# Reordering of the start-up rounds (pairs -2 to 1) of the hand-pipelined tower on all four compute engines

A Trainium2 kernel in raw Bass, reviewed for correctness before it was run.

## The reference

~~~python
import numpy as np
import jax
import jax.numpy as jnp
def _softmax(x, axis=-1):
    return jax.nn.softmax(x, axis=axis)
def _gelu(x):
    return jax.nn.gelu(x, approximate=True)
def _silu(x):
    return jax.nn.silu(x)
def _sigmoid(x):
    return jax.nn.sigmoid(x)
def _layernorm(x, axis=-1, eps=1e-05):
    m = jnp.mean(x, axis=axis, keepdims=True)
    v = jnp.var(x, axis=axis, keepdims=True)
    return (x - m) / jnp.sqrt(v + eps)
def _scatter_add(tgt, idx, src, axis=0):
    return tgt.at[idx].add(src)
def _segment_sum(src, seg, n):
    return jax.ops.segment_sum(src, seg, n)
kernel_name = 'mk_lm_tower_d1_tok_ids1024_r4_e623d8'
def setup_inputs(seed: int=0):
    np.random.seed(seed)
    _w = jnp.asarray
    def _rec_inputs():
        import jax
        import jax.numpy as jnp
        _rk = jax.random.key(seed)
        x = jax.random.randint(jax.random.fold_in(_rk, 1), (16, 128), 0, 30521, jnp.int32)
        mask_BS_i1_0 = jnp.where(jnp.ones((16, 128), dtype=bool), 1, 0).astype(jnp.int32)
        return (x, mask_BS_i1_0)
    x, mask_BS_i1_0 = _rec_inputs()
    def _L0_tok_setup():
        import jax, jax.numpy as jnp
        import numpy as np
        EPS = 1e-05
        key = jax.random.key(seed)
        ks = jax.random.split(key, 5)
        B, S, V, H, P, T = (32, 128, 30522, 256, 128, 2)
        input_ids = jax.random.randint(ks[0], (B, S), 0, V)
        token_type_ids = jax.random.randint(ks[1], (B, S), 0, T)
        token_W = jax.random.normal(ks[2], (V, H), dtype=jnp.float32)
        pos_W = jax.random.normal(ks[3], (P, H), dtype=jnp.float32)
        type_W = jax.random.normal(ks[4], (T, H), dtype=jnp.float32)
        ln_w = jnp.ones((H,), dtype=jnp.float32)
        ln_b = jnp.zeros((H,), dtype=jnp.float32)
        return {'input_ids': input_ids, 'token_type_ids': token_type_ids, 'token_W': token_W, 'pos_W': pos_W, 'type_W': type_W, 'ln_w': ln_w, 'ln_b': ln_b}
    _L0_tok_all = _L0_tok_setup()
    _L0_tok_in = {k: v for k, v in _L0_tok_all.items() if k in ('token_W', 'pos_W', 'type_W', 'ln_w', 'ln_b')}
    del _L0_tok_all
    def _L0_attn_setup():
        import jax, jax.numpy as jnp
        import numpy as np
        D_MODEL = 256
        N_HEADS = 16
        HEAD_D = D_MODEL // N_HEADS
        B, T = (4, 1024)
        ROPE_BASE = 10000.0
        def _rope(x):
            Bx, Tx, Dx = x.shape
            half = Dx // 2
            inv_freq = 1.0 / ROPE_BASE ** (jnp.arange(half, dtype=jnp.float32) / half)
            ang = jnp.arange(Tx, dtype=jnp.float32)[:, None] * inv_freq[None, :]
            cos, sin = (jnp.cos(ang), jnp.sin(ang))
            x1 = x[..., 0::2]
            x2 = x[..., 1::2]
            r1 = x1 * cos - x2 * sin
            r2 = x1 * sin + x2 * cos
            out = jnp.stack([r1, r2], axis=-1).reshape(Bx, Tx, Dx)
            return out
        key = jax.random.key(seed)
        k_x, k_q, k_k, k_v = jax.random.split(key, 4)
        x = jax.random.normal(k_x, (B, T, D_MODEL), dtype=jnp.float32)
        bound = np.sqrt(6.0 / (HEAD_D * N_HEADS))
        shp = (HEAD_D, HEAD_D, N_HEADS)
        w_q = jax.random.uniform(k_q, shp, jnp.float32, -bound, bound)
        w_k = jax.random.uniform(k_k, shp, jnp.float32, -bound, bound)
        w_v = jax.random.uniform(k_v, shp, jnp.float32, -bound, bound)
        return {'x': x, 'w_q': w_q, 'w_k': w_k, 'w_v': w_v}
    _L0_attn_all = _L0_attn_setup()
    _L0_attn_in = {k: v for k, v in _L0_attn_all.items() if k in ('w_q', 'w_k', 'w_v')}
    del _L0_attn_all
    def _L0_ffn_setup():
        import jax, jax.numpy as jnp
        import numpy as np
        B, S, DIM = (4, 1024, 256)
        BASE_COUPLING = 0.1
        NUM_CYCLES = 3
        def _gelu(x):
            return jax.nn.gelu(x, approximate=False)
        def _coupling_net(h, w1, b1, w2, b2, w3, b3, w4, b4):
            h = _gelu(h @ w1 + b1)
            h = _gelu(h @ w2 + b2)
            h = _gelu(h @ w3 + b3)
            return jax.nn.sigmoid(h @ w4 + b4)
        def _global_net(h, w1, b1, w2, b2, w3, b3):
            h = _gelu(h @ w1 + b1)
            h = _gelu(h @ w2 + b2)
            return jax.nn.sigmoid(h @ w3 + b3)
        def _twist(x):
            o_r, o_i, p_r, p_i = jnp.split(x, 4, axis=-1)
            return jnp.concatenate([p_r, -p_i, -o_r, o_i], axis=-1)
        key = jax.random.key(seed)
        ks = jax.random.split(key, 9)
        d = DIM
        def w(k, fan_in, fan_out):
            return jax.random.normal(k, (fan_in, fan_out), dtype=jnp.float32) / np.sqrt(fan_in).astype(np.float32)
        inp = {'x': jax.random.normal(ks[0], (B, S, d), dtype=jnp.float32)}
        cn_dims = [(d, d), (d, d // 2), (d // 2, d // 4), (d // 4, 1)]
        for i, (a, b) in enumerate(cn_dims):
            inp[f'cn_w{i + 1}'] = w(ks[1 + i], a, b)
            inp[f'cn_b{i + 1}'] = jnp.zeros((b,), dtype=jnp.float32)
        gc_dims = [(d, d // 2), (d // 2, d // 4), (d // 4, 1)]
        for i, (a, b) in enumerate(gc_dims):
            inp[f'gc_w{i + 1}'] = w(ks[5 + i], a, b)
            inp[f'gc_b{i + 1}'] = jnp.zeros((b,), dtype=jnp.float32)
        inp['adaptive_range'] = jnp.full((1,), 0.2, dtype=jnp.float32)
        return inp
    _L0_ffn_all = _L0_ffn_setup()
    _L0_ffn_in = {k: v for k, v in _L0_ffn_all.items() if k in ('cn_w1', 'cn_b1', 'cn_w2', 'cn_b2', 'cn_w3', 'cn_b3', 'cn_w4', 'cn_b4', 'gc_w1', 'gc_b1', 'gc_w2', 'gc_b2', 'gc_w3', 'gc_b3', 'adaptive_range')}
    del _L0_ffn_all
    return {'x': x, 'mask_BS_i1_0': mask_BS_i1_0, 'L0_tok_token_W': _L0_tok_in['token_W'], 'L0_tok_pos_W': _L0_tok_in['pos_W'], 'L0_tok_type_W': _L0_tok_in['type_W'], 'L0_tok_ln_w': _L0_tok_in['ln_w'], 'L0_tok_ln_b': _L0_tok_in['ln_b'], 'L0_attn_w_q': _L0_attn_in['w_q'], 'L0_attn_w_k': _L0_attn_in['w_k'], 'L0_attn_w_v': _L0_attn_in['w_v'], 'L0_ffn_cn_w1': _L0_ffn_in['cn_w1'], 'L0_ffn_cn_b1': _L0_ffn_in['cn_b1'], 'L0_ffn_cn_w2': _L0_ffn_in['cn_w2'], 'L0_ffn_cn_b2': _L0_ffn_in['cn_b2'], 'L0_ffn_cn_w3': _L0_ffn_in['cn_w3'], 'L0_ffn_cn_b3': _L0_ffn_in['cn_b3'], 'L0_ffn_cn_w4': _L0_ffn_in['cn_w4'], 'L0_ffn_cn_b4': _L0_ffn_in['cn_b4'], 'L0_ffn_gc_w1': _L0_ffn_in['gc_w1'], 'L0_ffn_gc_b1': _L0_ffn_in['gc_b1'], 'L0_ffn_gc_w2': _L0_ffn_in['gc_w2'], 'L0_ffn_gc_b2': _L0_ffn_in['gc_b2'], 'L0_ffn_gc_w3': _L0_ffn_in['gc_w3'], 'L0_ffn_gc_b3': _L0_ffn_in['gc_b3'], 'L0_ffn_adaptive_range': _L0_ffn_in['adaptive_range']}
def reference(x, mask_BS_i1_0, L0_tok_token_W, L0_tok_pos_W, L0_tok_type_W, L0_tok_ln_w, L0_tok_ln_b, L0_attn_w_q, L0_attn_w_k, L0_attn_w_v, L0_ffn_cn_w1, L0_ffn_cn_b1, L0_ffn_cn_w2, L0_ffn_cn_b2, L0_ffn_cn_w3, L0_ffn_cn_b3, L0_ffn_cn_w4, L0_ffn_cn_b4, L0_ffn_gc_w1, L0_ffn_gc_b1, L0_ffn_gc_w2, L0_ffn_gc_b2, L0_ffn_gc_w3, L0_ffn_gc_b3, L0_ffn_adaptive_range):
    import jax
    import jax.numpy as jnp
    def _L0_tok_ref(input_ids, token_type_ids, token_W, pos_W, type_W, ln_w, ln_b):
        import jax, jax.numpy as jnp
        import numpy as np
        EPS = 1e-05
        S = input_ids.shape[-1]
        te = token_W[input_ids]
        tte = type_W[token_type_ids]
        pe = pos_W[:S][None, :, :]
        e = te + tte + pe
        mean = jax.lax.stop_gradient(jnp.mean(e, axis=-1, keepdims=True))
        var = jax.lax.stop_gradient(jnp.var(e, axis=-1, keepdims=True))
        normalized = (e - mean) / jnp.sqrt(var + EPS)
        return normalized * ln_w + ln_b
    def _L0_attn_ref(x, w_q, w_k, w_v):
        import jax, jax.numpy as jnp
        import numpy as np
        D_MODEL = 256
        N_HEADS = 16
        HEAD_D = D_MODEL // N_HEADS
        B, T = (4, 1024)
        ROPE_BASE = 10000.0
        def _rope(x):
            Bx, Tx, Dx = x.shape
            half = Dx // 2
            inv_freq = 1.0 / ROPE_BASE ** (jnp.arange(half, dtype=jnp.float32) / half)
            ang = jnp.arange(Tx, dtype=jnp.float32)[:, None] * inv_freq[None, :]
            cos, sin = (jnp.cos(ang), jnp.sin(ang))
            x1 = x[..., 0::2]
            x2 = x[..., 1::2]
            r1 = x1 * cos - x2 * sin
            r2 = x1 * sin + x2 * cos
            out = jnp.stack([r1, r2], axis=-1).reshape(Bx, Tx, Dx)
            return out
        Bx, Tx, Dx = x.shape
        d = Dx // N_HEADS
        xh = x.reshape(Bx, Tx, d, N_HEADS)
        q = jnp.einsum('btqh,qdh->btdh', xh, w_q).reshape(Bx, Tx, Dx)
        k = jnp.einsum('btkh,kdh->btdh', xh, w_k).reshape(Bx, Tx, Dx)
        v = jnp.einsum('btvh,vdh->btdh', xh, w_v).reshape(Bx, Tx, Dx)
        q = _rope(q)
        k = _rope(k)
        gamma = 1.0 / jnp.sqrt(jnp.float32(Dx))
        scores = jnp.einsum('bqd,bkd->bqk', q, k) * gamma
        causal = jnp.tril(jnp.ones((Tx, Tx), dtype=bool))
        scores = jnp.where(causal[None], scores, -jnp.inf)
        attn = jax.nn.softmax(scores, axis=-1)
        y = jnp.einsum('bqt,btd->bqd', attn, v)
        return y
    def _L0_ffn_ref(x, cn_w1, cn_b1, cn_w2, cn_b2, cn_w3, cn_b3, cn_w4, cn_b4, gc_w1, gc_b1, gc_w2, gc_b2, gc_w3, gc_b3, adaptive_range):
        import jax, jax.numpy as jnp
        import numpy as np
        B, S, DIM = (4, 1024, 256)
        BASE_COUPLING = 0.1
        NUM_CYCLES = 3
        def _gelu(x):
            return jax.nn.gelu(x, approximate=False)
        def _coupling_net(h, w1, b1, w2, b2, w3, b3, w4, b4):
            h = _gelu(h @ w1 + b1)
            h = _gelu(h @ w2 + b2)
            h = _gelu(h @ w3 + b3)
            return jax.nn.sigmoid(h @ w4 + b4)
        def _global_net(h, w1, b1, w2, b2, w3, b3):
            h = _gelu(h @ w1 + b1)
            h = _gelu(h @ w2 + b2)
            return jax.nn.sigmoid(h @ w3 + b3)
        def _twist(x):
            o_r, o_i, p_r, p_i = jnp.split(x, 4, axis=-1)
            return jnp.concatenate([p_r, -p_i, -o_r, o_i], axis=-1)
        global_context = x.mean(axis=1, keepdims=True)
        gf = _global_net(global_context, gc_w1, gc_b1, gc_w2, gc_b2, gc_w3, gc_b3)
        out = x
        for _ in range(NUM_CYCLES):
            tf = _coupling_net(out, cn_w1, cn_b1, cn_w2, cn_b2, cn_w3, cn_b3, cn_w4, cn_b4)
            combined = 0.7 * gf + 0.3 * tf
            coupling = BASE_COUPLING + adaptive_range * (combined - 0.5) * 2.0
            out = out + coupling * _twist(out)
        return out
    h = _L0_tok_ref(x, mask_BS_i1_0, L0_tok_token_W, L0_tok_pos_W, L0_tok_type_W, L0_tok_ln_w, L0_tok_ln_b)
    h = h + _L0_attn_ref(_layernorm(h, axis=-1), L0_attn_w_q, L0_attn_w_k, L0_attn_w_v)
    h = h + _L0_ffn_ref(_layernorm(h, axis=-1), L0_ffn_cn_w1, L0_ffn_cn_b1, L0_ffn_cn_w2, L0_ffn_cn_b2, L0_ffn_cn_w3, L0_ffn_cn_b3, L0_ffn_cn_w4, L0_ffn_cn_b4, L0_ffn_gc_w1, L0_ffn_gc_b1, L0_ffn_gc_w2, L0_ffn_gc_b2, L0_ffn_gc_w3, L0_ffn_gc_b3, L0_ffn_adaptive_range)
    return h
_drawn_inputs = setup_inputs
def setup_inputs(seed=0):
    import zlib
    import numpy as np
    out = dict(_drawn_inputs(seed))
    spreads = {'L0_tok_ln_w': (1.0, 0.2),
     'L0_tok_ln_b': (0.0, 0.1),
     'L0_ffn_cn_b1': (0.0, 2.0),
     'L0_ffn_cn_b2': (0.0, 2.0),
     'L0_ffn_cn_b3': (0.0, 2.0),
     'L0_ffn_gc_b1': (0.0, 0.8),
     'L0_ffn_gc_b2': (0.0, 0.8)}
    factors = {'L0_attn_w_q': 8.0,
     'L0_attn_w_k': 8.0,
     'L0_ffn_cn_w1': 6.94,
     'L0_ffn_cn_w2': 5.918,
     'L0_ffn_cn_w3': 7.518,
     'L0_ffn_cn_w4': 6.514,
     'L0_ffn_gc_w1': 8.0,
     'L0_ffn_gc_w2': 8.0,
     'L0_ffn_gc_w3': 6.698}
    for name, (base, spread) in spreads.items():
        noise = np.random.default_rng([zlib.crc32(name.encode()), seed]).standard_normal(out[name].shape)
        drawn = base * np.exp(spread * noise) if base else spread * noise
        out[name] = jnp.asarray(drawn.astype(out[name].dtype))
    for name, factor in factors.items():
        out[name] = (out[name] * factor).astype(out[name].dtype)
    return out
~~~

## The kernel before

This version passed the check below.

Parts that the change does not touch are left out, as marked.

~~~python
from contextlib import ExitStack
import numpy as np
import concourse.bass as bass
from concourse import mybir
ALU = mybir.AluOpType
ACT = mybir.ActivationFunctionType
F32 = mybir.dt.float32
I32 = mybir.dt.int32
AX = mybir.AxisListType
P = 128
NB = 16
D = 256
H = 16
HD = D // H
PAIRS = NB // 2
GROUPS = NB // 4
NG = 4 * P
CYCLES = 3
EPS = 1e-5
BASE_COUPLING = 0.1
SCORE_SCALE = 1.0 / 16.0
MASKED = -1e30
FIRST_PAIRS = 5
C_IDENT, C_COS, C_SIN, C_MASK, C_HEAD, C_SIGN = 0, P, 2 * P, 3 * P, 4 * P, 4 * P + H // 2
C_END = C_SIGN + 1
# ... lines 26 to 31 left out
F_END = F_AR + 1
F_SCALE, F_BIAS, F_BETA, F_NBETA = range(4)
def tower(nc, ids, emb, consts, attn_w, ffn_w, token_w, out):
    ctx = ExitStack()
    with ctx:
        def sb(name, shape, dt=F32):
            return ctx.enter_context(nc.sbuf_tensor(name, shape, dt))
        def sem(name):
            return ctx.enter_context(nc.semaphore(name))
# ... lines 41 to 61 left out
        st_e = sb("st_e", [P, 2, 6]); mv_e = sb("mv_e", [P, 2, 2]); ve_e = sb("ve_e", [P, 2]); nm_e = sb("nm_e", [P, 2])
        rs_e = sb("rs_e", [P, 2]); nb_e = sb("nb_e", [P, 2])
        st_a = sb("st_a", [P, 2, 6]); mv_a = sb("mv_a", [P, 2, 2]); ve_a = sb("ve_a", [P, 2]); nm_a = sb("nm_a", [P, 2])
        rs_a = sb("rs_a", [P, 2]); nb_a = sb("nb_a", [P, 2])
        st_f = sb("st_f", [P, 2, 6]); mv_f = sb("mv_f", [P, 2, 2]); ve_f = sb("ve_f", [P, 2]); nm_f = sb("nm_f", [P, 2])
        xn = sb("xn", [P, 2, 2, P])
        xT = sb("xT", [P, 2, 2, P])
        tcos = sb("tcos", [P, 2, 2, 2, P])
        tsin = sb("tsin", [P, 2, 2, 2, P])
        rot = sb("rot", [P, 2, 2, 2, P])
        v_sb = sb("v_sb", [P, 2, D])
        sc = sb("sc", [P, 2, P])
        nmax = sb("nmax", [P, 2])
        prob = sb("prob", [P, 2, P])
        psum_row = sb("psum_row", [P, 2])
# ... lines 77 to 99 left out
        banks = [ctx.enter_context(nc.psum_tensor(f"bank{i}", [P, 512], F32)) for i in range(8)]
# ... lines 101 to 103 left out
        v_ps = banks[3][:, :].rearrange("p (j a i) -> p j a i", j=2, a=2)
        s_ps = banks[4][:, 0:2 * P].rearrange("p (j t) -> p j t", j=2)
        pt_ps = banks[4][:, 2 * P:4 * P].rearrange("p (j t) -> p j t", j=2)
        y_ps = banks[6][:, :].rearrange("p (j d) -> p j d", j=2)
# ... lines 108 to 116 left out
        sin_b = con[:, C_SIN:C_SIN + P].unsqueeze(1).broadcast_to([P, 4, P])
        mask = con[:, C_MASK:C_MASK + P]
        lnw = emb_sb[:, E_LNW:E_LNW + D]
        lnb = emb_sb[:, E_LNB:E_LNB + D]
        w1 = fw[:, F_W1:F_W1 + 2 * D].rearrange("p (k n) -> p k n", k=2)
# ... lines 122 to 124 left out
        gw2 = fw[:, F_G2:F_G2 + 64]
        def w_attn(m, par):
            return wqkv[:, 2 * m + par, :, :].rearrange("p d i -> p (d i)")
        ids_in = sem("ids_in"); emb_in = sem("emb_in"); ln_in = sem("ln_in"); con_in = sem("con_in")
        aw_in = sem("aw_in"); fw_in = sem("fw_in"); out_done = sem("out_done")
# ... lines 130 to 133 left out
        wqkv_ready = sem("wqkv_ready"); ffn_ready = sem("ffn_ready"); half_ready = sem("half_ready")
        e_stats = sem("e_stats"); e_mv = sem("e_mv"); e_var = sem("e_var"); e_rstd = sem("e_rstd")
        e_norm = sem("e_norm"); e_scaled = sem("e_scaled"); h0_ready = sem("h0_ready")
        a_stats = sem("a_stats"); a_mv = sem("a_mv"); a_var = sem("a_var"); a_rstd = sem("a_rstd")
        xn_ready = sem("xn_ready")
        xn_turned = sem("xn_turned"); xT_ready = sem("xT_ready")
        q_ready = sem("q_ready"); k_ready = sem("k_ready")
        q_parts = sem("q_parts"); k_parts = sem("k_parts"); rot_ready = sem("rot_ready")
        scored = sem("scored"); sc_ready = sem("sc_ready"); prob_ready = sem("prob_ready")
        prob_turned = sem("prob_turned"); probT_ready = sem("probT_ready")
        v_made = sem("v_made"); v_ready = sem("v_ready"); y_made = sem("y_made")
        rinv_ready = sem("rinv_ready"); h1_ready = sem("h1_ready")
# ... lines 146 to 159 left out
        def at_least(eng, s, v):
            if not (isinstance(v, int) and v <= 0):
                eng.wait_ge(s, v)
        def wait_alone(eng, s, v):
            if isinstance(v, int):
                return at_least(eng, s, v)
            v = eng.to_reg(v)
            eng.wait_ge(con_in, 16)
            eng.wait_ge(s, v)
        def phases(eng, body):
            body(-2, "D")
            body(-1, "DE")
            body(0, "DEX")
            body(1, "DEXA")
            body(2, "DEXAF")
            with eng.Fori(3, PAIRS - 2) as i:
                body(i, "DEXAF")
            body(PAIRS - 2, "EXAF")
            body(PAIRS - 1, "XAF")
            body(PAIRS, "AF")
        def row_of(b):
            return h[:, bass.ds(b, 1), :].rearrange("p o d -> p (o d)")
        block = ctx.enter_context(nc.Block())
        @block.sync
        def _(sp):
            sp.dma_start(ids_sb[:, :], ids).then_inc(ids_in, 16)
            sp.dma_start(emb_sb[:, 0:E_LNW], emb[:, 0:E_LNW]).then_inc(emb_in, 16)
            sp.dma_start(emb_sb[:, E_LNW:5 * D], emb[:, E_LNW:5 * D]).then_inc(ln_in, 16)
            sp.dma_start(con[:, :], consts).then_inc(con_in, 16)
            sp.dma_start(aw[:, :, :], attn_w).then_inc(aw_in, 16)
            sp.dma_start(fw[:, :], ffn_w).then_inc(fw_in, 16)
            for g in range(GROUPS):
                sp.wait_ge(h_out, 8 * (g + 1))
                sp.dma_start(out[4 * g:4 * g + 4].rearrange("b t d -> t b d"),
                             h[:, 4 * g:4 * g + 4, :]).then_inc(out_done, 16)
            sp.wait_ge(out_done, 16 * GROUPS)
        @block.gpsimd
        def _(pool):
            def gather(b):
                pool.wait_ge(prefilled, b + 1)
                pool.indirect_dma_start(
                    out=h[:, b, :], out_offset=None, in_=token_w,
                    in_offset=bass.IndirectOffsetOnAxis(ap=ids_sb[:, b:b + 1], axis=0),
                    compute_op=ALU.add,
                ).then_inc(rows_in[b] if b < 2 * FIRST_PAIRS else rest_in, 16)
            pool.wait_ge(ids_in, 16)
            pool.wait_ge(ln_in, 16)
            for b in range(4):
                gather(b)
            later = iter(range(4, NB))
            def gather_more(i):
                if isinstance(i, int) and i < 3:
                    for _, b in zip(range(1), later):
                        gather(b)
            def rstd(out_r, out_b, ve, nm, done, ready):
                pool.tensor_tensor(out_r, ve[:, :], neg_half[:, :], ALU.pow).then_inc(ready, 1)
                pool.wait_ge(ready, done + 1)
                pool.tensor_tensor(out_b, nm[:, :], out_r, ALU.mult).then_inc(ready, 1)
            def attention_rstd(i):
                pool.wait_ge(a_var, 2 * (i + 2))
                at_least(pool, xn_ready, 2 * (i + 1))
                rstd(rs_a[:, :], nb_a[:, :], ve_a, nm_a, 2 * (i + 1), a_rstd)
                gather_more(i)
            def embedding_rstd(i):
                pool.wait_ge(e_var, 2 * (i + 3))
                at_least(pool, e_norm, 2 * (i + 2))
                rstd(rs_e[:, :], nb_e[:, :], ve_e, nm_e, 2 * (i + 2), e_rstd)
                gather_more(i)
            def body(i, what):
                first_pairs = isinstance(i, int) and i <= 0
                if "D" in what and not first_pairs:
                    embedding_rstd(i)
                if "E" in what and first_pairs and i == 0:
                    attention_rstd(i)
                if "X" in what:
                    for m, parts in enumerate((q_parts, k_parts)):
                        pool.wait_ge(parts, i + 1)
                        if m == 0:
                            at_least(pool, scored, i)
                        pool.tensor_tensor(rot[:, m, 0], tcos[:, m, 0], tsin[:, m, 1], ALU.subtract).then_inc(rot_ready, 1)
                        pool.tensor_tensor(rot[:, m, 1], tcos[:, m, 1], tsin[:, m, 0], ALU.add).then_inc(rot_ready, 1)
                if "D" in what and first_pairs:
                    embedding_rstd(i)
                if "E" in what and not (first_pairs and i == 0):
                    attention_rstd(i)
                if "D" in what:
                    for j in range(2):
                        row = row_of(2 * i + 4 + j)
                        pool.wait_ge(e_norm, 2 * (i + 2) + j + 1)
                        pool.tensor_tensor(row, row, lnw, ALU.mult).then_inc(e_scaled, 1)
                    gather_more(i)
                if "A" in what:
                    pool.wait_ge(f_var, 2 * i)
                    cols = bass.ds(2 * i - 2, 2)
                    rstd(x2r[:, cols], x2nm[:, cols], ve_f, nm_f, 2 * (i - 1), f_rstd)
            phases(pool, body)
            pool.wait_ge(f_rstd, 2 * PAIRS)
            for b in range(NB):
                pool.tensor_scalar(xf[:, b, :], h[:, b, :], x2r[:, b:b + 1], x2nm[:, b:b + 1],
                                   ALU.mult, ALU.add).then_inc(xf_ready, 1)
            for n in range(GROUPS):
                c = cpl[:, n % 2].rearrange("p j t -> p (j t)")
                cols = slice(n * NG, (n + 1) * NG)
                pool.wait_ge(cpl_ready, n + 1)
                at_least(pool, tw_new, n)
                pool.tensor_tensor(ut[:, 0, :], pre[:, 0, cols], c, ALU.mult).then_inc(ut_ready, 1)
                pool.wait_ge(ut1_ready, n + 1)
                pool.wait_ge(up_ready, n + 1)
                pool.wait_ge(ut_ready, n + 1)
                pool.tensor_tensor(tw[:, :, cols], tw[:, :, cols], ut[:, :, :], ALU.subtract).then_inc(tw_new, 1)
            steps = [0]
# ... lines 271 to 279 left out
            step(pool.tensor_scalar(ccol[:, 0:2, :], tcol[:, 0:2, :], ar03[:, :], 1.0, ALU.mult, ALU.mult))
            step(pool.tensor_tensor(ccol[:, 0:2, :], ccol[:, 0:2, :], both, ALU.add))
            step(pool.tensor_tensor(c12[:, :], c1, c2, ALU.mult), wait=False)
            step(pool.tensor_tensor(fix[:, F_BETA, :], c1, c2, ALU.add))
            step(pool.tensor_scalar(slope[:, F_BETA, :], c12[:, :], -1.0, 1.0, ALU.mult, ALU.add), wait=False)
            step(pool.tensor_scalar(fix[:, F_NBETA, :], fix[:, F_BETA, :], -1.0, 1.0, ALU.mult, ALU.mult))
            a2col = slope[:, F_BETA, :]
# ... lines 287 to 290 left out
            step(pool.tensor_tensor(slope[:, F_BIAS, :], fix[:, F_NBETA, :], x2nm[:, :], ALU.mult))
            pool.tensor_scalar(fix[:, F_SCALE, :], fix[:, F_SCALE, :], 1.0, 1.0, ALU.add, ALU.mult).then_inc(factors_ready, 1)
            for g in range(GROUPS):
                pool.wait_ge(ab_ready, g + 1)
                for b in range(4 * g + 2, 4 * g + 4):
                    pool.tensor_scalar(h[:, b, :], h[:, b, :], fac[:, g % 2, F_SCALE, b % 4:b % 4 + 1],
                                       fac[:, g % 2, F_BIAS, b % 4:b % 4 + 1],
                                       ALU.mult, ALU.add).then_inc(mixed_by_pool, 1)
        @block.tensor
        def _(pe):
            pe.wait_ge(con_in, 16)
            def turn_second_input(i):
                pe.wait_ge(x2_ready, 2 * (i - 1))
                if not isinstance(i, int) or i < PAIRS:
                    pe.wait_ge(xT_ready, i + 1)
                else:
                    pe.wait_ge(x2T_ready, i - 2)
                for j in range(2):
                    for a in range(2):
                        mm = pe.transpose(tr_ps[:, j, a, :], x2[:, j, a * P:(a + 1) * P], ident)
                mm.then_inc(x2_turned, 1)
            def layer1(i, w, ps, left, made):
                at_least(pe, left, i - 2)
                for m in range(2):
                    for k in range(2):
                        mm = pe.matmul(ps[:, m, :], w[:, k, m * P:(m + 1) * P],
                                       x2T[:, k, :, :].rearrange("p j t -> p (j t)"),
                                       start=(k == 0), stop=(k == 1))
                mm.then_inc(made, 1)
            def body(i, what):
                if "X" in what:
                    pe.wait_ge(xn_ready, 2 * (i + 1))
                    at_least(pe, x2T_ready, i - 2)
                    for j in range(2):
                        for par in range(2):
                            mm = pe.transpose(tr_ps[:, j, par, :], xn[:, j, par, :], ident)
                    mm.then_inc(xn_turned, 1)
                if "A" in what:
                    pe.wait_ge(rot_ready, 4 * i)
                    at_least(pe, probT_ready, i - 1)
                    for j in range(2):
                        for par in range(2):
                            mm = pe.matmul(s_ps[:, j, :], rot[:, 0, par, j, :], rot[:, 1, par, j, :],
                                           start=(par == 0), stop=(par == 1))
                    mm.then_inc(scored, 1)
                if "X" in what:
                    pe.wait_ge(xT_ready, i + 1)
                    if isinstance(i, int) and i == 0:
                        pe.wait_ge(wqkv_ready, 1)
                    for m, (ps, used, made) in enumerate(((q_ps, q_parts, q_ready), (k_ps, k_parts, k_ready))):
                        at_least(pe, used, i)
                        for par in range(2):
                            mm = pe.matmul(ps[:, par, :], w_attn(m, par),
                                           xT[:, par, :, :].rearrange("p j t -> p (j t)"),
                                           start=True, stop=True)
                        mm.then_inc(made, 1)
                if "F" in what:
                    turn_second_input(i)
                if "A" in what:
                    pe.wait_ge(prob_ready, 2 * i)
                    for j in range(2):
                        mm = pe.transpose(pt_ps[:, j, :], prob[:, j, :], ident)
                    mm.then_inc(prob_turned, 1)
                if "X" in what:
                    at_least(pe, v_ready, i)
                    for j in range(2):
                        for par in range(2):
                            mm = pe.matmul(v_ps[:, j, par, :], xT[:, par, j, :], w_attn(2, par),
                                           start=True, stop=True)
                    mm.then_inc(v_made, 1)
                if "A" in what:
                    pe.wait_ge(probT_ready, i)
                    pe.wait_ge(v_ready, i)
                    at_least(pe, h1_ready, 2 * (i - 1))
                    for j in range(2):
                        mm = pe.matmul(y_ps[:, j, :], probT[:, j, :], v_sb[:, j, :], start=True, stop=True)
                    mm.then_inc(y_made, 1)
                if "F" in what:
                    pe.wait_ge(x2T_ready, i - 1)
                    if isinstance(i, int) and i == 2 or not isinstance(i, int):
                        pe.wait_ge(ffn_ready, 4)
                    layer1(i, w1, pre_ps, pre_out, pre_made)
# ... lines 373 to 375 left out
            def layer2(n):
                pe.wait_ge(a1_ready, n + 1)
                at_least(pe, a2_ready, n - 1)
                for k in range(2):
                    mm = pe.matmul(l2_ps[n % 2][:, :], w2[:, k, :], a1[:, n % 2, k, :],
                                   start=(k == 0), stop=(k == 1))
                mm.then_inc(l2_made, 1)
            def layer3(n):
                pe.wait_ge(a2_ready, n + 1)
                at_least(pe, a3_ready, n - 1)
                pe.matmul(l3_ps[n % 2][0:64, :], w3, a2[:, n % 2, :], start=True, stop=True).then_inc(l3_made, 1)
            def layer4(n):
# ... lines 388 to 399 left out
                for j in range(4):
                    mm = pe.matmul(zcol_ps[n % 2][:, j:j + 1], a3[:, n % 2, j * P:(j + 1) * P],
                                   fw[0:64, F_W4:F_W4 + 1], start=True, stop=True)
                mm.then_inc(zcol_made, 1)
            layer2(0)
            layer2(1)
# ... lines 406 to 411 left out
            for k in range(2):
                mm = pe.matmul(g_ps[:, 0:NB], gw1[:, k, :], gsum[:, k, :], start=(k == 0), stop=(k == 1))
            mm.then_inc(g_mm, 1)
            layer4(0)
            pe.wait_ge(g_act, 1)
# ... lines 417 to 428 left out
        def _(act):
            items = CYCLES * GROUPS
            def first(n):
# ... lines 432 to 434 left out
                else:
                    act.wait_ge(pre_new, n - GROUPS + 1)
                at_least(act, l2_made, n - 1)
                for k in range(2):
                    ins = act.activation(a1[:, n % 2, k, :], pre[:, k, g * NG:(g + 1) * NG], ACT.Gelu,
                                         bias=fw[:, F_B1 + k:F_B1 + k + 1])
                ins.then_inc(a1_ready, 1)
            def second_input(p):
                wait_alone(act, f_rstd, 2 * (p + 1))
                wait_alone(act, x2_turned, p)
                for j in range(2):
                    act.activation(x2[:, j, :], row_of(2 * p + j), ACT.Identity,
                                   bias=x2nm[:, bass.ds(2 * p + j, 1)],
                                   scale=x2r[:, bass.ds(2 * p + j, 1)]).then_inc(x2_ready, 1)
            def turned_second_input(i):
                act.wait_ge(x2_turned, i - 1)
                at_least(act, tw_made, i - 2)
                at_least(act, mean_ready, i - 2)
                act.activation(x2T[:, :, :, :], tr_ps.rearrange("p j a t -> p a j t"),
                               ACT.Copy).then_inc(x2T_ready, 1)
            def layer1_out(i, dst, ps, made, out_sem):
                act.wait_ge(made, i - 1)
                act.activation(dst[:, :, bass.ds((i - 2) * (2 * P), 2 * P)], ps, ACT.Copy).then_inc(out_sem, 1)
            def body(i, what):
                if "X" in what:
                    act.wait_ge(xn_turned, i + 1)
                    at_least(act, v_made, i)
                    act.activation(xT[:, :, :, :], tr_ps.rearrange("p j a t -> p a j t"),
                                   ACT.Copy).then_inc(xT_ready, 1)
                if "F" in what:
                    second_input(i - 2)
                if "A" in what:
                    for j in range(2):
                        act.wait_ge(sc_ready, 2 * (i - 1) + j + 1)
                        if j == 0:
                            at_least(act, prob_turned, i - 1)
                            at_least(act, rinv_ready, i - 1)
                        act.activation(prob[:, j, :], sc[:, j, :], ACT.Exp, bias=nmax[:, j:j + 1], scale=-1.0,
                                       accum_out=psum_row[:, j:j + 1]).then_inc(prob_ready, 1)
                if "F" in what:
                    turned_second_input(i)
                if "A" in what:
                    act.wait_ge(prob_turned, i)
                    at_least(act, y_made, i - 1)
                    act.activation(probT[:, :, :], pt_ps, ACT.Copy).then_inc(probT_ready, 1)
                if "X" in what:
                    act.wait_ge(v_made, i + 1)
                    at_least(act, y_made, i)
                    act.activation(v_sb[:, :, :].rearrange("p j (i a) -> p j a i", a=2), v_ps,
                                   ACT.Copy).then_inc(v_ready, 1)
                if "D" in what:
                    wait_alone(act, e_rstd, 2 * (i + 3))
                    for j in range(2):
                        act.activation(row_of(2 * i + 4 + j), row_of(2 * i + 4 + j), ACT.Identity,
                                       bias=nb_e[:, j:j + 1], scale=rs_e[:, j:j + 1]).then_inc(e_norm, 1)
                if what == "AF":
                    act.wait_ge(fw_in, 16)
                    first(0)
                if "F" in what:
                    layer1_out(i, pre, pre_ps, pre_made, pre_out)
                if "E" in what:
                    wait_alone(act, a_rstd, 2 * (i + 2))
                    wait_alone(act, xn_turned, i + 1)
                    for j in range(2):
                        act.activation(xn[:, j, :, :], row_of(2 * i + 2 + j).rearrange("p (i a) -> p a i", a=2),
                                       ACT.Identity, bias=nb_a[:, j:j + 1],
                                       scale=rs_a[:, j:j + 1]).then_inc(xn_ready, 1)
                if "F" in what:
                    layer1_out(i, tw, tw_ps, tw_made, tw_out)
            phases(act, body)
            def second(n):
                act.wait_ge(l2_made, n + 1)
                at_least(act, l3_made, n - 1)
                act.activation(a2[:, n % 2, :], l2_ps[n % 2][:, :], ACT.Gelu,
                               bias=fw[:, F_B2:F_B2 + 1]).then_inc(a2_ready, 1)
            def third(n):
                act.wait_ge(l3_made, n + 1)
                at_least(act, zcol_made, n - 1)
                act.activation(a3[:, n % 2, :], l3_ps[n % 2][0:64, :], ACT.Gelu,
                               bias=fw[0:64, F_B3:F_B3 + 1]).then_inc(a3_ready, 1)
            def last(n):
                g = n % GROUPS
                if n < items - GROUPS:
                    act.wait_ge(l4_made, n + 1)
                    at_least(act, cpl_ready, n - 1)
                    act.activation(tz[:, n % 2, :], l4_ps[n % 2][:, :], ACT.Tanh, bias=half_b4[:, :],
                                   scale=0.5).then_inc(tz_ready, 1)
                act.wait_ge(zcol_made, n + 1)
                act.activation(tcol[:, n // GROUPS, 4 * g:4 * g + 4], zcol_ps[n % 2][:, 0:4], ACT.Tanh,
                               bias=half_b4[:, :], scale=0.5).then_inc(tcol_ready, 1)
            def alpha_rows(g):
                act.wait_ge(ab_ready, g + 1)
                for b in range(4 * g, 4 * g + 2):
                    act.activation(h[:, b, :], h[:, b, :], ACT.Identity,
                                   bias=fac[:, g % 2, F_BIAS, b % 4:b % 4 + 1],
                                   scale=fac[:, g % 2, F_SCALE, b % 4:b % 4 + 1]).then_inc(mixed_by_act, 1)
            act.wait_ge(half_ready, 2)
            first(1)
# ... lines 533 to 540 left out
            act.wait_ge(g_mm, 1)
            act.activation(g1[:, :], g_ps[:, 0:NB], ACT.Gelu, bias=fw[:, F_GB1:F_GB1 + 1],
                           scale=1.0 / P).then_inc(g_act, 1)
            act.wait_ge(g_mm, 2)
            act.activation(g2[:, :], g_ps[0:64, 0:NB], ACT.Gelu,
                           bias=fw[0:64, F_GB2:F_GB2 + 1]).then_inc(g_act, 1)
            last(0)
            third(1)
            act.wait_ge(g_mm, 3)
            act.activation(tg[:, :], g_ps[:, 0:NB], ACT.Tanh, bias=half_gb3[:, :],
                           scale=0.5).then_inc(g_act, 1)
            first(3)
            second(2)
# ... lines 554 to 564 left out
        def _(dve):
# ... lines 566 to 570 left out
            dve.tensor_tensor(pos0[:, :], emb_sb[:, E_POS:E_POS + D], emb_sb[:, E_TYPE0:E_TYPE0 + D],
                              ALU.add).then_inc(prep, 1)
            dve.tensor_tensor(tdiff[:, :], emb_sb[:, E_TYPE1:E_TYPE1 + D], emb_sb[:, E_TYPE0:E_TYPE0 + D],
                              ALU.subtract).then_inc(prep, 1)
            dve.wait_ge(prep, 5)
            def prefill(rows):
                for b in rows:
                    dve.scalar_tensor_tensor(out=h[:, b, :], in0=tdiff[:, :], scalar=typef[:, b:b + 1],
                                             in1=pos0[:, :], op0=ALU.mult, op1=ALU.add).then_inc(prefilled, 1)
            prefill(range(4))
            dve.wait_ge(ln_in, 16)
            dve.wait_ge(con_in, 16)
# ... lines 583 to 598 left out
            def layernorm_stats(rows, st, mv, ve, nm, stats, mvs, var, rstd_made, done):
# ... lines 600 to 604 left out
                at_least(dve, rstd_made, 2 * done)
                dve.wait_ge(mvs, 2 * done + 2)
                dve.tensor_scalar(ve[:, :], mv[:, :, 1], EPS, None, ALU.add).then_inc(var, 1)
                dve.tensor_scalar(nm[:, :], mv[:, :, 0], -1.0, None, ALU.mult).then_inc(var, 1)
            def attention_stats(i):
                rows = [row_of(2 * i + 2), row_of(2 * i + 3)]
                for j in range(2):
                    wait_alone(dve, e_scaled, 2 * (i + 1) + j + 1)
                    dve.tensor_tensor(rows[j], rows[j], lnb, ALU.add).then_inc(h0_ready, 1)
                wait_alone(dve, h0_ready, 2 * (i + 2))
                layernorm_stats(rows, st_a, mv_a, ve_a, nm_a, a_stats, a_mv, a_var, a_rstd, i + 1)
            def embedding_stats(i):
                if isinstance(i, int) and i < FIRST_PAIRS - 2:
                    for j in range(2):
                        dve.wait_ge(rows_in[2 * (i + 2) + j], 16)
                else:
                    dve.wait_ge(rest_in, 16 * (NB - 2 * FIRST_PAIRS))
                layernorm_stats([row_of(2 * i + 4), row_of(2 * i + 5)], st_e, mv_e, ve_e, nm_e,
                                e_stats, e_mv, e_var, e_rstd, i + 2)
            def body(i, what):
                first_pairs = isinstance(i, int) and i <= 0
                if "A" in what:
                    wait_alone(dve, prob_ready, 2 * (i - 1))
                    wait_alone(dve, scored, i)
                    for j in range(2):
                        dve.tensor_tensor_reduce(sc[:, j, :], s_ps[:, j, :], mask, -SCORE_SCALE, 3e38,
                                                 ALU.add, ALU.min, nmax[:, j:j + 1]).then_inc(sc_ready, 1)
                if "D" in what and (not first_pairs or i < 0):
                    embedding_stats(i)
                if "E" in what and first_pairs:
                    attention_stats(i)
                if first_pairs and i < 0:
                    prefill(range(4 + 6 * (i + 2), 10 + 6 * (i + 2)))
                if "X" in what:
                    for m, (made, parts) in enumerate(((q_ready, q_parts), (k_ready, k_parts))):
                        dve.wait_ge(made, i + 1)
                        if m == 0:
                            at_least(dve, rot_ready, 4 * i)
                        ps = banks[1 + m][:, :].rearrange("p (c t) -> p c t", c=4)
                        dve.tensor_tensor(tcos[:, m].rearrange("p a j t -> p (a j) t"), ps, cos_b, ALU.mult)
                        dve.tensor_tensor(tsin[:, m].rearrange("p a j t -> p (a j) t"), ps, sin_b,
                                          ALU.mult).then_inc(parts, 1)
                if "D" in what and first_pairs and i == 0:
                    embedding_stats(i)
                if "E" in what and not first_pairs:
                    attention_stats(i)
                if "F" in what:
                    mean_token(i)
                if "A" in what:
                    dve.wait_ge(prob_ready, 2 * i)
                    dve.reciprocal(rinv[:, :], psum_row[:, :]).then_inc(rinv_ready, 1)
                    dve.wait_ge(rinv_ready, i)
                    dve.wait_ge(y_made, i)
                    mine = [row_of(2 * i - 2), row_of(2 * i - 1)]
                    for j in range(2):
                        dve.scalar_tensor_tensor(out=mine[j], in0=y_ps[:, j, :], scalar=rinv[:, j:j + 1],
                                                 in1=mine[j], op0=ALU.mult, op1=ALU.add).then_inc(h1_ready, 1)
                    wait_alone(dve, h1_ready, 2 * i)
                    layernorm_stats(mine, st_f, mv_f, ve_f, nm_f, f_stats, f_mv, f_var, f_rstd, i - 1)
            def mean_token(i):
                dve.wait_ge(x2T_ready, i - 1)
                dve.tensor_reduce(gsum[:, :, bass.ds(2 * i - 4, 2)], x2T[:, :, :, :], AX.X,
                                  ALU.add).then_inc(mean_ready, 1)
            phases(dve, body)
            mean_token(PAIRS + 1)
            dve.wait_ge(g_act, 3)
            dve.wait_ge(prep, 7)
            dve.tensor_scalar(base[:, :], tg[:, :], ar07[:, :], BASE_COUPLING, ALU.mult,
                              ALU.add).then_inc(base_ready, 1)
            dve.wait_ge(base_ready, 1)
            updates = (CYCLES - 1) * GROUPS
            def products(n):
                g, s = n % GROUPS, n % 2
                dve.wait_ge(tz_ready, n + 1)
                at_least(dve, up_ready, n - 1)
                at_least(dve, ut_ready, min(n - 1, GROUPS))
                dve.scalar_tensor_tensor(out=cpl[:, s], in0=tz[:, s, :].rearrange("p (j t) -> p j t", j=4),
                                         scalar=ar03[:, :], op0=ALU.mult, op1=ALU.add,
                                         in1=base[:, 4 * g:4 * g + 4].unsqueeze(2).broadcast_to([P, 4, P])
                                         ).then_inc(cpl_ready, 1)
# ... lines 685 to 695 left out
                dve.tensor_tensor(up[:, s], tw[:, :, g * NG:(g + 1) * NG], c, ALU.mult).then_inc(up_ready, 1)
            def add(n):
                cols = slice(n % GROUPS * NG, (n % GROUPS + 1) * NG)
                if n < GROUPS:
                    dve.wait_ge(ut_ready, n + 1)
                dve.wait_ge(up_ready, n + 1)
                dve.wait_ge(a1_ready, n + 1)
                dve.tensor_tensor(pre[:, :, cols], pre[:, :, cols], up[:, n % 2], ALU.add).then_inc(pre_new, 1)
            for n in range(updates):
                products(n)
                add(n)
            dve.wait_ge(factors_ready, 1)
            steps = [0]
# ... lines 709 to 712 left out
            for g in range(GROUPS):
# ... lines 714 to 716 left out
                step(dve.scalar_tensor_tensor(out=c3, in0=tcol[:, 2, q], scalar=ar03[:, :],
                                              in1=base[:, q], op0=ALU.mult, op1=ALU.add))
                step(dve.tensor_tensor(part[:, :, :], slope[:, :, q], c3.unsqueeze(1).broadcast_to([P, 4, 4]), ALU.mult))
                dve.tensor_tensor(fac[:, g % 2], fix[:, :, q], part[:, :, :], ALU.add).then_inc(ab_ready, 1)
                dve.wait_ge(ab_ready, g + 1)
                dve.wait_ge(xf_ready, 4 * (g + 1))
                for b in range(4 * g, 4 * g + 4):
# ... lines 724 to 729 left out
                    dve.scalar_tensor_tensor(out=hq[:, 0::3, :], in0=xq[:, 2:0:-1, :],
                                             scalar=fac[:, g % 2, F_BETA, b % 4:b % 4 + 1],
                                             in1=hq[:, 0::3, :], op0=ALU.mult, op1=ALU.add).then_inc(h_out, 1)
                    dve.scalar_tensor_tensor(out=hq[:, 1:3, :], in0=xq[:, 3::-3, :],
                                             scalar=fac[:, g % 2, F_NBETA, b % 4:b % 4 + 1],
                                             in1=hq[:, 1:3, :], op0=ALU.mult, op1=ALU.add).then_inc(h_out, 1)
def _constants():
    c = np.zeros((P, C_END), np.float32)
# ... lines 738 to 744 left out
    c[:, C_SIGN] = np.where(np.arange(P) < 64, -1.0, 1.0)
    return c
def kernel(**inputs):
    import concourse.bacc as bacc
# ... lines 749 to 751 left out
    def rows(v):
        return np.broadcast_to(v[None, :], (P, v.shape[0]))
    emb = np.concatenate([a["L0_tok_pos_W"], rows(a["L0_tok_type_W"][0]), rows(a["L0_tok_type_W"][1]),
                          rows(a["L0_tok_ln_w"]), rows(a["L0_tok_ln_b"])], axis=1)
# ... lines 756 to 779 left out
    args = [nc.dram_tensor(k, v.shape, mybir.dt.from_np(v.dtype), kind="ExternalInput").ap()
            for k, v in arrays.items()]
    out = nc.dram_tensor("out", (NB, P, D), F32, kind="ExternalOutput").ap()
    tower(nc, *args, out)
    r = run_bass_kernel_spmd(nc, [arrays], core_ids=[0])
    return r.results[0]["out"]
~~~

## The change

The first rounds of the software pipeline only fill it, so the work that feeds the next round is put ahead of the work that finishes an older pair. For rounds -2 to 1, chosen by `starting(i)`, embedding and attention layernorm work runs early on Pool, ACT and DVE, and the first score matmul and its row minima move behind the Q and K work. Repeated blocks become helpers such as `weigh_embedding`, `normalise_tokens`, `scores` and `row_minima`. From round 2 on, the loop included, the order stays as it was.

~~~diff
--- before.py
+++ after.py
@@ -176,8 +176,10 @@
                 body(i, "DEXAF")
             body(PAIRS - 2, "EXAF")
             body(PAIRS - 1, "XAF")
             body(PAIRS, "AF")
+        def starting(i):
+            return isinstance(i, int) and i <= 1
         def row_of(b):
             return h[:, bass.ds(b, 1), :].rearrange("p o d -> p (o d)")
         block = ctx.enter_context(nc.Block())
         @block.sync
@@ -224,31 +226,33 @@
                 pool.wait_ge(e_var, 2 * (i + 3))
                 at_least(pool, e_norm, 2 * (i + 2))
                 rstd(rs_e[:, :], nb_e[:, :], ve_e, nm_e, 2 * (i + 2), e_rstd)
                 gather_more(i)
+            def weigh_embedding(i):
+                for j in range(2):
+                    row = row_of(2 * i + 4 + j)
+                    pool.wait_ge(e_norm, 2 * (i + 2) + j + 1)
+                    pool.tensor_tensor(row, row, lnw, ALU.mult).then_inc(e_scaled, 1)
+                gather_more(i)
             def body(i, what):
-                first_pairs = isinstance(i, int) and i <= 0
-                if "D" in what and not first_pairs:
+                if "D" in what:
                     embedding_rstd(i)
-                if "E" in what and first_pairs and i == 0:
-                    attention_rstd(i)
+                if starting(i):
+                    if "E" in what:
+                        attention_rstd(i)
+                    if "X" in what:
+                        weigh_embedding(i)
                 if "X" in what:
                     for m, parts in enumerate((q_parts, k_parts)):
                         pool.wait_ge(parts, i + 1)
                         if m == 0:
                             at_least(pool, scored, i)
                         pool.tensor_tensor(rot[:, m, 0], tcos[:, m, 0], tsin[:, m, 1], ALU.subtract).then_inc(rot_ready, 1)
                         pool.tensor_tensor(rot[:, m, 1], tcos[:, m, 1], tsin[:, m, 0], ALU.add).then_inc(rot_ready, 1)
-                if "D" in what and first_pairs:
-                    embedding_rstd(i)
-                if "E" in what and not (first_pairs and i == 0):
+                if "E" in what and not starting(i):
                     attention_rstd(i)
-                if "D" in what:
-                    for j in range(2):
-                        row = row_of(2 * i + 4 + j)
-                        pool.wait_ge(e_norm, 2 * (i + 2) + j + 1)
-                        pool.tensor_tensor(row, row, lnw, ALU.mult).then_inc(e_scaled, 1)
-                    gather_more(i)
+                if "D" in what and not (starting(i) and "X" in what):
+                    weigh_embedding(i)
                 if "A" in what:
                     pool.wait_ge(f_var, 2 * i)
                     cols = bass.ds(2 * i - 2, 2)
                     rstd(x2r[:, cols], x2nm[:, cols], ve_f, nm_f, 2 * (i - 1), f_rstd)
@@ -316,24 +320,26 @@
                         mm = pe.matmul(ps[:, m, :], w[:, k, m * P:(m + 1) * P],
                                        x2T[:, k, :, :].rearrange("p j t -> p (j t)"),
                                        start=(k == 0), stop=(k == 1))
                 mm.then_inc(made, 1)
+            def scores(i):
+                pe.wait_ge(rot_ready, 4 * i)
+                at_least(pe, probT_ready, i - 1)
+                for j in range(2):
+                    for par in range(2):
+                        mm = pe.matmul(s_ps[:, j, :], rot[:, 0, par, j, :], rot[:, 1, par, j, :],
+                                       start=(par == 0), stop=(par == 1))
+                mm.then_inc(scored, 1)
             def body(i, what):
                 if "X" in what:
                     pe.wait_ge(xn_ready, 2 * (i + 1))
                     at_least(pe, x2T_ready, i - 2)
                     for j in range(2):
                         for par in range(2):
                             mm = pe.transpose(tr_ps[:, j, par, :], xn[:, j, par, :], ident)
                     mm.then_inc(xn_turned, 1)
-                if "A" in what:
-                    pe.wait_ge(rot_ready, 4 * i)
-                    at_least(pe, probT_ready, i - 1)
-                    for j in range(2):
-                        for par in range(2):
-                            mm = pe.matmul(s_ps[:, j, :], rot[:, 0, par, j, :], rot[:, 1, par, j, :],
-                                           start=(par == 0), stop=(par == 1))
-                    mm.then_inc(scored, 1)
+                if "A" in what and not starting(i):
+                    scores(i)
                 if "X" in what:
                     pe.wait_ge(xT_ready, i + 1)
                     if isinstance(i, int) and i == 0:
                         pe.wait_ge(wqkv_ready, 1)
@@ -343,8 +349,10 @@
                             mm = pe.matmul(ps[:, par, :], w_attn(m, par),
                                            xT[:, par, :, :].rearrange("p j t -> p (j t)"),
                                            start=True, stop=True)
                         mm.then_inc(made, 1)
+                if "A" in what and starting(i):
+                    scores(i)
                 if "F" in what:
                     turn_second_input(i)
                 if "A" in what:
                     pe.wait_ge(prob_ready, 2 * i)
@@ -451,8 +459,20 @@
                 at_least(act, tw_made, i - 2)
                 at_least(act, mean_ready, i - 2)
                 act.activation(x2T[:, :, :, :], tr_ps.rearrange("p j a t -> p a j t"),
                                ACT.Copy).then_inc(x2T_ready, 1)
+            def normalise_embedding(i):
+                wait_alone(act, e_rstd, 2 * (i + 3))
+                for j in range(2):
+                    act.activation(row_of(2 * i + 4 + j), row_of(2 * i + 4 + j), ACT.Identity,
+                                   bias=nb_e[:, j:j + 1], scale=rs_e[:, j:j + 1]).then_inc(e_norm, 1)
+            def normalise_tokens(i):
+                wait_alone(act, a_rstd, 2 * (i + 2))
+                wait_alone(act, xn_turned, i + 1)
+                for j in range(2):
+                    act.activation(xn[:, j, :, :], row_of(2 * i + 2 + j).rearrange("p (i a) -> p a i", a=2),
+                                   ACT.Identity, bias=nb_a[:, j:j + 1],
+                                   scale=rs_a[:, j:j + 1]).then_inc(xn_ready, 1)
             def layer1_out(i, dst, ps, made, out_sem):
                 act.wait_ge(made, i - 1)
                 act.activation(dst[:, :, bass.ds((i - 2) * (2 * P), 2 * P)], ps, ACT.Copy).then_inc(out_sem, 1)
             def body(i, what):
@@ -460,8 +480,13 @@
                     act.wait_ge(xn_turned, i + 1)
                     at_least(act, v_made, i)
                     act.activation(xT[:, :, :, :], tr_ps.rearrange("p j a t -> p a j t"),
                                    ACT.Copy).then_inc(xT_ready, 1)
+                if starting(i):
+                    if "D" in what:
+                        normalise_embedding(i)
+                    if "E" in what:
+                        normalise_tokens(i)
                 if "F" in what:
                     second_input(i - 2)
                 if "A" in what:
                     for j in range(2):
@@ -481,25 +506,17 @@
                     act.wait_ge(v_made, i + 1)
                     at_least(act, y_made, i)
                     act.activation(v_sb[:, :, :].rearrange("p j (i a) -> p j a i", a=2), v_ps,
                                    ACT.Copy).then_inc(v_ready, 1)
-                if "D" in what:
-                    wait_alone(act, e_rstd, 2 * (i + 3))
-                    for j in range(2):
-                        act.activation(row_of(2 * i + 4 + j), row_of(2 * i + 4 + j), ACT.Identity,
-                                       bias=nb_e[:, j:j + 1], scale=rs_e[:, j:j + 1]).then_inc(e_norm, 1)
+                if "D" in what and not starting(i):
+                    normalise_embedding(i)
                 if what == "AF":
                     act.wait_ge(fw_in, 16)
                     first(0)
                 if "F" in what:
                     layer1_out(i, pre, pre_ps, pre_made, pre_out)
-                if "E" in what:
-                    wait_alone(act, a_rstd, 2 * (i + 2))
-                    wait_alone(act, xn_turned, i + 1)
-                    for j in range(2):
-                        act.activation(xn[:, j, :, :], row_of(2 * i + 2 + j).rearrange("p (i a) -> p a i", a=2),
-                                       ACT.Identity, bias=nb_a[:, j:j + 1],
-                                       scale=rs_a[:, j:j + 1]).then_inc(xn_ready, 1)
+                if "E" in what and not starting(i):
+                    normalise_tokens(i)
                 if "F" in what:
                     layer1_out(i, tw, tw_ps, tw_made, tw_out)
             phases(act, body)
             def second(n):
@@ -621,21 +638,19 @@
                     dve.wait_ge(rest_in, 16 * (NB - 2 * FIRST_PAIRS))
                 layernorm_stats([row_of(2 * i + 4), row_of(2 * i + 5)], st_e, mv_e, ve_e, nm_e,
                                 e_stats, e_mv, e_var, e_rstd, i + 2)
             def body(i, what):
-                first_pairs = isinstance(i, int) and i <= 0
-                if "A" in what:
-                    wait_alone(dve, prob_ready, 2 * (i - 1))
-                    wait_alone(dve, scored, i)
-                    for j in range(2):
-                        dve.tensor_tensor_reduce(sc[:, j, :], s_ps[:, j, :], mask, -SCORE_SCALE, 3e38,
-                                                 ALU.add, ALU.min, nmax[:, j:j + 1]).then_inc(sc_ready, 1)
-                if "D" in what and (not first_pairs or i < 0):
+                if starting(i):
+                    if "D" in what:
+                        embedding_stats(i)
+                    if "E" in what:
+                        attention_stats(i)
+                    if i < 0:
+                        prefill(range(4 + 6 * (i + 2), 10 + 6 * (i + 2)))
+                if "A" in what and not starting(i):
+                    row_minima(i)
+                if "D" in what and not starting(i):
                     embedding_stats(i)
-                if "E" in what and first_pairs:
-                    attention_stats(i)
-                if first_pairs and i < 0:
-                    prefill(range(4 + 6 * (i + 2), 10 + 6 * (i + 2)))
                 if "X" in what:
                     for m, (made, parts) in enumerate(((q_ready, q_parts), (k_ready, k_parts))):
                         dve.wait_ge(made, i + 1)
                         if m == 0:
@@ -643,11 +658,11 @@
                         ps = banks[1 + m][:, :].rearrange("p (c t) -> p c t", c=4)
                         dve.tensor_tensor(tcos[:, m].rearrange("p a j t -> p (a j) t"), ps, cos_b, ALU.mult)
                         dve.tensor_tensor(tsin[:, m].rearrange("p a j t -> p (a j) t"), ps, sin_b,
                                           ALU.mult).then_inc(parts, 1)
-                if "D" in what and first_pairs and i == 0:
-                    embedding_stats(i)
-                if "E" in what and not first_pairs:
+                if "A" in what and starting(i):
+                    row_minima(i)
+                if "E" in what and not starting(i):
                     attention_stats(i)
                 if "F" in what:
                     mean_token(i)
                 if "A" in what:
@@ -660,8 +675,14 @@
                         dve.scalar_tensor_tensor(out=mine[j], in0=y_ps[:, j, :], scalar=rinv[:, j:j + 1],
                                                  in1=mine[j], op0=ALU.mult, op1=ALU.add).then_inc(h1_ready, 1)
                     wait_alone(dve, h1_ready, 2 * i)
                     layernorm_stats(mine, st_f, mv_f, ve_f, nm_f, f_stats, f_mv, f_var, f_rstd, i - 1)
+            def row_minima(i):
+                wait_alone(dve, prob_ready, 2 * (i - 1))
+                wait_alone(dve, scored, i)
+                for j in range(2):
+                    dve.tensor_tensor_reduce(sc[:, j, :], s_ps[:, j, :], mask, -SCORE_SCALE, 3e38,
+                                             ALU.add, ALU.min, nmax[:, j:j + 1]).then_inc(sc_ready, 1)
             def mean_token(i):
                 dve.wait_ge(x2T_ready, i - 1)
                 dve.tensor_reduce(gsum[:, :, bass.ds(2 * i - 4, 2)], x2T[:, :, :, :], AX.X,
                                   ALU.add).then_inc(mean_ready, 1)
~~~

## The check

The check is the build for the chip, then a run in the instruction-level simulator with its race detector on. The run must end, and the outputs must be finite and agree with the reference within bounds. The ways it can end:

A. it passes
B. a data race: two accesses to the same memory (SBUF, PSUM or DRAM) that nothing orders, a PSUM bank conflict among them
C. a semaphore race: a wait that different increments can meet, or an increment or clear that is not ordered with a wait and can change what the wait sees
D. deadlock or hang: instructions wait on each other for ever, whether the build finds the cycle, the simulator stops, or the run times out
E. NaN or inf turns up in an output or on the way
F. wrong values: finite, but they differ from the reference by more than the check allows
G. a read of memory that was never written or still holds another tile's data, or an access out of bounds
H. the build refuses the kernel: no space, an operand or instruction that the hardware rules do not allow, or a check of the builder such as low-precision accumulation
I. the chip stops the program with an error

## The review, before the run

Only program order within each engine changes. Each wait keeps its threshold, so the risks are a cycle of waits, a hazard that only the old order closed, or a block issued twice or never.

**Coverage.** `starting(i)` is true for i = -2, -1, 0, 1 and false for the `Fori` variable.
- Pool: `weigh_embedding` runs in the late branch for -2 and -1 (no "X"), in the early branch for 0 and 1, and late again from 2. That is once per "D" round.
- ACT `normalise_*`, DVE `*_stats`, `row_minima` and PE `scores` sit under complementary conditions.
- `row_minima` is defined after `body` but before `phases(dve, body)` runs.

**Gathers.** There are still two `gather_more` calls at -2 and three at each of -1 to 2. Rows 4-5, 6-8, 9-11, 12-14 and 15 are issued in those rounds.
- Row 9 needs `prefilled` 10, which DVE reaches in round -2.
- Row 10 needs 11, which DVE reaches in round -1 without waiting on Pool's round 0.
- `embedding_stats(0)` needs rows 4 and 5, and `embedding_stats(1)` needs 6 and 7. All are issued at least one Pool round earlier.

**Round 0, cycle search.**
- DVE `embedding_stats(0)` needs `e_rstd` 4, and `attention_stats(0)` needs `e_scaled` 4. Both come from Pool round -1.
- Pool then has `e_var` 6, `e_norm` 4, `a_var` 4 and `xn_ready` 2, so both rstds run.
- ACT copies xT first (`xn_turned` 1), then has `e_rstd` 6 and `a_rstd` 4.
- Pool's `weigh_embedding(0)` gets `e_norm` 5 and 6, then rot waits for `q_parts` 1. Q/K need only xT and the weights.
- ACT's v copy now follows the normalisations. PE needs `v_ready` 1 only in round 1, and PE's round 0 finishes without it.

**Round 1, the place least to be trusted.** PE runs transposes, Q/K, then `scores(1)`.
- Q/K need `q_parts` and `k_parts` 1, already met.
- `scores(1)` needs `rot_ready` 4 from Pool's round 0.
- DVE runs both stats, then the products (`q_ready` 2, `rot_ready` 4), then `row_minima(1)` (`scored` 1).
- Pool's rot(1) needs `q_parts` 2 and `scored` 1. Neither depends on rot(1).
- ACT's early `normalise_tokens(1)` needs `a_rstd` 6, hence `a_var` 6, hence `e_scaled` 6. The last comes from `weigh_embedding(0)`, so nothing depends on pair 0's exp.
- The exp, prob transpose, v and y chain keeps its order.

**Into round 2.** `xn_ready` is 6, `e_norm` 8 and `e_scaled` 8. `rot_ready` reaches 8 before `scores(2)`, and Pool's `f_var` 2 comes from DVE's round 1 tail. The steady order starts from the same counts as before.

**Buffers reused in flight.**
- `rs_e`/`nb_e`: Pool waits `at_least(pool, e_norm, 2 * (i + 2))`. `rs_a`/`nb_a` wait for `xn_ready`.
- `ve`/`nm`: DVE waits `at_least(dve, rstd_made, 2 * done)`.
- `xn`: ACT waits `xn_turned` i+1 before refilling, so an earlier refill is still behind the transposes.
- `xT`: ACT waits `v_made` i, which follows all Q/K/V reads of the previous pair.
- `rot`: overwritten only after `scored` i. `tcos`/`tsin` only after `rot_ready` 4i.
- `sc`, `nmax`: guarded by `prob_ready` 2(i-1). `psum_row` is guarded by `rinv_ready`.
- Rows of `h`: in one round ACT's D and E touch rows 2i+4.. and 2i+2.., which are disjoint. The DVE, Pool and ACT handoffs per row keep their semaphores.

**PSUM.** Scores and transposed probabilities share `banks[4]`. PE writes scores only after `probT_ready` i-1, DVE reads after `scored`, and PE writes `pt_ps` after `prob_ready` 2i, which follows DVE's reads. Q and K banks wait for `q_parts`/`k_parts`, the v bank for `v_ready`. The Trainium skill's PSUM page says collisions go by bank and quadrant, and no pair of engines becomes unordered here.

**Semaphores.** Each pipeline semaphore keeps one incrementing engine, in the same sequence. `rows_in` stays one per DMA, and `rest_in` is awaited only at its full 96.

**Numerics, shapes, build.** Operands, dtypes and instruction forms are unchanged. Preparation of the weights is not shown, but the change does not touch it.

Chances: A 93%, B 2%, C 1%, D 2%, E 0.3%, F 0.7%, G 0.4%, H 0.4%, I 0.2%.

Forecast: A

## The result

The version passed the check.

## Which parts matter

Each of these was run through the same check:

- the change without its part at lines 625 to 664 (from `first_pairs = isinstance(i, int) and i <= 0`) of the kernel before: passed the check

## Why

Rounds -2 and -1 keep their old order on every engine. Pool's `weigh_embedding` still comes last there, and DVE's order of `embedding_stats`, `attention_stats`, `prefill` was already the old one. Only rounds 0 and 1 really move, and no wait threshold changes. The questions are therefore whether a waiter now stands in front of what feeds it, and whether a buffer lost its guard.

**Round 0.**
- DVE now runs `embedding_stats(0)` and `attention_stats(0)` ahead of the Q and K products. They need `e_rstd` 4 and `e_scaled` 4, both raised by Pool in round -1.
- Pool then raises `e_rstd` and `a_rstd` to 6 and 4, and waits for `e_norm` 5 and 6 in `weigh_embedding(0)`.
- On ACT the xT copy stands first in code order, then `normalise_embedding(0)`, then `normalise_tokens(0)`. PE's Q and K are released by `xT_ready` 1 before ACT can block on Pool's work of that round.

**Round 1.**
- PE runs the transposes, then Q and K, then `scores(1)`. Q and K need `q_parts` 1, `k_parts` 1 and `xT_ready` 2. `scores(1)` needs `rot_ready` 4, raised by Pool's round 0.
- Pool reaches rot for this round after `weigh_embedding(1)`. It waits for `q_parts` 2 and `scored` 1, and neither needs that rot.
- `attention_stats(1)` needs `e_scaled` 6, which `weigh_embedding(0)` gave in round 0.

**The run with a part left out.** With DVE's `body` in its old order and the other engines changed, the check still passes. In round 0 `embedding_stats(0)` then stands behind the products, while Pool waits first for `e_var` 6. That chain ends at the products, Q and K, and `xT_ready` 1, which ACT gives before it asks for `e_rstd`. In round 1 `row_minima(1)` stands first and waits for `scored` 1, and PE reaches it without any DVE work of that round. DVE's new order is thus not what correctness rests on.

**Slips that would break it (not run).**
- `weigh_embedding(i)` ahead of `embedding_rstd(i)` on Pool would be a cycle. Pool would wait for `e_norm`, ACT would wait for `e_rstd` in front of that increment, and Pool would raise `e_rstd` only later.
- In the version with DVE's old order, `normalise_embedding(0)` ahead of ACT's xT copy would also be a cycle: ACT waits for `e_rstd` 6, Pool for `e_var` 6, DVE for `q_ready` 1, and PE for `xT_ready` 1.

**Buffers.** Each guard still stands in front of its write, in a helper or in `body`.
- `xn` is refilled after `wait_alone(act, xn_turned, i + 1)`.
- `nb_e` and `rs_e` are rewritten after `at_least(pool, e_norm, 2 * (i + 2))`, and `rot` after `at_least(pool, scored, i)`.
- In bank 4, DVE's read of the scores follows `scored`, and PE's write of `pt_ps` follows `prob_ready`.
- No value is computed differently, and every block is still issued once in each round that calls for it.

**Gathers.** There are still two `gather_more` calls in round -2 and three in each of -1 to 2. Rows 4 to 15 are all issued, each before the statistics that await it.

The evidence does not show how much time the reorder saves. It does not test Pool's, PE's or ACT's part left out alone. It also does not say which other orders would hang.

## On a chip

The simulator pass leaves open whether putting the feeding work first shortens the start-up on a chip, since nothing shown is a timing. The Trainium skill's SBUF page says a DVE instruction with two SBUF inputs contends with a GpSimd instruction that reads SBUF, so the new neighbours on DVE and Pool may slow each other there.

## The review in hindsight

The forecast was right. The deciding step was the round-by-round search for a cycle, above all "Q/K need only xT and the weights" for round 0 and "`scores(1)` needs `rot_ready` 4 from Pool's round 0" for round 1. These show that PE's Q and K in round 0 and `scores(1)` in round 1 wait for nothing that depends on them.

The run with DVE's old order fits that reading: the same two facts, with ACT's xT copy first, end the chains there too.

One small gap is real. The review never says that rounds -2 and -1 come out in the old order on every engine. Its cycle search starts at round 0, and that fact would have given the reason.

## What to carry to other kernels

When only program order inside engines changes, first list the rounds whose order really differs. Then, for each moved wait, name the instruction that meets it and check that it is not behind a wait that depends on the moved block. Check that each reuse guard moved with its write, that no two accesses were kept apart by the old program order alone, and that each block is still issued exactly once in each round that calls for it. If a version with one engine's order put back also passes, that engine's new order is not what the pass rests on.
